# A change to a kernel

A Trainium2 kernel in raw Bass. Each change is traced through the code before it is run; then its result is given, and at the end why.

## The inputs

From the reference program:

~~~python
kernel_name = 'mk_recurrent_d2_jaxref_r8_d5fcc0'
~~~

The reference program's inputs, by name, type and shape:

~~~text
L0_attn_x: float32 [8, 256, 128]
L0_attn_W_in: float32 [256, 128]
L0_attn_W_conv: float32 [128, 1, 4]
L0_attn_b_conv: float32 [128]
L0_attn_W_xproj: float32 [32, 128]
L0_attn_W_dt: float32 [128, 128]
L0_attn_b_dt: float32 [128]
L0_attn_A_log: float32 [128, 16]
L0_attn_ln_gamma: float32 [128]
L0_attn_ln_beta: float32 [128]
L0_attn_W_out: float32 [128, 128]
L0_attn_b_out: float32 [128]
L0_ffn_Wr: float32 [128, 8]
L0_ffn_br: float32 [8]
L0_ffn_ln_g: float32 [128]
L0_ffn_ln_b: float32 [128]
L0_ffn_W1: float32 [8, 128, 512]
L0_ffn_b1: float32 [8, 512]
L0_ffn_W2: float32 [8, 512, 128]
L0_ffn_b2: float32 [8, 128]
L1_attn_in_proj_w: float32 [512, 128]
L1_attn_conv_w: float32 [256, 1, 4]
L1_attn_conv_b: float32 [256]
L1_attn_x_proj_w: float32 [192, 64]
L1_attn_dt_proj_w: float32 [256, 16]
L1_attn_dt_proj_b: float32 [256]
L1_attn_A_log: float32 [256, 16]
L1_attn_Dskip: float32 [256]
L1_attn_out_proj_w: float32 [128, 256]
L1_ffn_w_router: float32 [128, 8]
L1_ffn_w_gating: float32 [128, 8]
L1_ffn_w_gate: float32 [8, 128, 512]
L1_ffn_w_up: float32 [8, 128, 512]
L1_ffn_w_down: float32 [8, 512, 128]
~~~

## The kernel

This version passes the check below. Parts that the changes do not touch are left out, as marked.

~~~python
import concourse.bass as bass
from concourse import mybir
from contextlib import ExitStack
F32 = mybir.dt.float32
F32R = mybir.dt.float32r
ALU = mybir.AluOpType
ACT = mybir.ActivationFunctionType
AXX = mybir.AxisListType.X
B, L, D = 8, 256, 128
NB = 2
T = NB * L
PAIRS = B // NB
TT = T // 128
E, FT = 8, 4
UNITS = E * FT
N = 16
KC = 4
J1 = 2
C1 = J1 * N
Y_BANK, OUT_BANK, HID_BANK, DRIVE_BANK, UP_BANK, DX_BANK, HEAD_BANK = 0, 1, 2, 4, 5, 6, 7
RING = 4
SIX = 6
# ... lines 23 to 25 left out
LATE = 6
LAG0, LAG1 = 2, 3
SELECT_AT = FT + LAG0
GROUP = 4
GATE_TEMP = 0.1
EPS = 1e-5
V0 = dict(conv=0, bconv=4, bdt=5, alog=6, gam=22, bet=23, lng=24, lnb=25, b1=26)
# ... lines 33 to 41 stand in the diff
EXTRA = {3: "xi0", 4: "xi1", 5: "z0", 6: "z1"}
PE1 = {6: "xnT", 8: "logits", 9: "xi0a", 10: "xi0b", 13: "row0 xi1a", 14: "xi1b", 15: "cwT", 17: "dt0", 18: "z0",
       21: "row1", 22: "z1", 23: "dt1"}
ACT1 = {5: "xn", 7: "xnT", 10: "lexp", 14: "row0", 17: "cwT", 19: "dt0", 22: "row1", 25: "dt1", 27: "ln", 29: "hand xr",
        30: "dec0"}
DVE1 = {1: "stat1", 2: "var1", 4: "xn", 9: "lmax", 11: "soft1", 12: "soft2", 13: "soft3", 21: "rest0", 26: "rest1",
        29: "del0", 30: "low"}
POOL1 = {2: "var1", 21: "less0", 27: "less1"}
# ... lines 50 to 54 left out
PLACE = [k % SIX for k in range(UNITS - FT)] + [0, 1, 4, 5]
SUM_LAG0, SUM_LAG1 = 5, 4
PRODS = 2
PAIR = 4
# ... lines 59 to 65 stand in the diff
def now(slots, u):
    if isinstance(slots, dict):
        return slots.get(u, "").split()
    return [c for c, at in enumerate(slots) if at == u]
def steps(slots):
    return " ".join(slots.values()).split()
def tile_of(step):
    digits = [c for c in step if c.isdigit()]
# ... lines 74 to 81 stand in the diff
assert FIRST + steps(BETWEEN) == steps(HEAD0)
BANK0 = [s for s in steps(HEAD0) if s in "xnT xfT xin logits z onehot dt row".split()]
BANK1 = [s for s in steps(HEAD1) if s in "xnT xi0 xi1 logits z0 z1 cwT row0 dt0 row1 dt1".split()]
STREAM = [item for e in range(E) for item in ([EXTRA[e]] if e in EXTRA else []) + list(range(FT * e, FT * e + FT))]
assert len(STREAM) % HIDS == 0
def stream_bank(item):
    return HID_BANK + STREAM.index(item) % HIDS
def stream_before(item, extras):
    items = [k for k in STREAM if extras or isinstance(k, int)]
    at, bank = STREAM.index(item), stream_bank(item)
# ... lines 92 to 102 left out
        self.sem, self.per0, self.per1, self.start = sem, per0, per1, start
    def at0(self, i, n):
        return i * self.per0 + n + self.start
# ... lines 106 to 109 left out
        self.eng, self.sem, self.n = eng, sem, 0
# ... lines 111 to 114 left out
def build(nc, x, out, x1, crow, cwrow, w):
    ctx = ExitStack()
    with ctx:
        sb = lambda name, shape, dt=F32: ctx.enter_context(nc.sbuf_tensor(name, shape, dt))
        def tiles(ap):
            return ap.rearrange("p (k d) -> p k d", k=TT)
# ... lines 121 to 124 left out
        bank = [ctx.enter_context(nc.psum_tensor(f"bank{k}", [128, 512], F32)) for k in range(8)]
        brb, bout, b2 = sb("brb", [128, E]), sb("bout", [128, D]), sb("b2", [E, D])
# ... lines 127 to 135 left out
        w_out0, w_in1, w_r1, w_row1 = (part[n] for n in ("w_out0", "w_in1", "w_r1", "w_row1"))
# ... lines 137 to 147 left out
        xt, xn = sb("xt", [128, TT, D]), sb("xn", [128, TT, D])
# ... lines 149 to 157 left out
        veps_t, rstd_t = sb("veps_t", [128, TT]), sb("rstd_t", [128, TT])
        xpad = sb("xpad", [128, 1, NB, KC - 1 + L])
        xs = sb("xs", [128, J1, T])
        sz = sb("sz", [128, J1, T])
        lg, lexp = sb("lg", [128, 2 * TT, E]), sb("lexp", [128, 2 * TT, E])
        lmax, lsum, linv = sb("lmax", [128, 2 * TT]), sb("lsum", [128, 2 * TT]), sb("linv", [128, 2 * TT])
        eq, onehot, cw = sb("eq", [128, TT, E]), sb("onehot", [128, TT, E]), sb("cw", [128, TT, E])
# ... lines 165 to 169 left out
        conv, th = sp_e[:, J1 - 1:, :], sp_x[:, J1 - 1, :]
        rows = sb("rows", [96, J1, T])
        XH, XL, XR = sb("XH", [128, T], F32R), sb("XL", [128, T], F32R), sb("XR", [128, T])
        hp = sb("hp", [128, TT])
        delta = sb("delta", [128, J1, T])
        dx = bank[DX_BANK][:, :]
# ... lines 176 to 182 left out
        sg, hid = sb("sg", [128, SIX, T]), sb("hid", [128, 2, T])
        xf, XFT, ohF = tiles(sg[:, 0, :]), sg[:, 1, :], szm[0:E, 0, :]
        yT, ynT = xd, xd[:, 1, :]
        xr, so = sb("xr", [128, TT, D]), sb("so", [128, TT, D])
        yn = so
        yfT = sb("yfT", [128, T])
# ... lines 189 to 197 left out
        x_in, r_in, x_out = sig("x_in", 16, 16), sig("r_in", 16, 16), sig("x_out", 16, 16)
# ... lines 199 to 212 left out
        xh_ready, xl_ready, xr_ready, sel_ready = sig("xh_ready"), sig("xl_ready"), sig("xr_ready"), sig("sel_ready", E, 0)
        delta_ready, dx_ready = sig("delta_ready", 1, J1), sig("dx_ready", 1, J1)
        kept_ready, hp_ready = sig("kept_ready", 0, 1), sig("hp_ready", 1, 0)
        drive_ready, decay_ready = sig("drive_ready", N, C1), sig("decay_ready", N, C1)
        state_ready, state_used = sig("state_ready", N, C1), sig("state_used", N, C1)
        group_ready, summed = sig("group_ready", N // GROUP, ENTRIES), sig("summed", N // GROUP, ENTRIES)
        hid_ps, hid_ready, down_done = sig("hid_ps", UNITS, UNITS), sig("hid_ready", UNITS, UNITS, 2), sig("down_done", UNITS, UNITS, 2)
        xw_ready, silu_ready, up_ps = sig("xw_ready", 0, E), sig("silu_ready", 0, UNITS, 2), sig("up_ps", 0, UNITS, FT + 1)
        yfT_ready, yf_ps, tg_ready, g_ready = sig("yfT_ready", 0, 1), sig("yf_ps"), sig("tg_ready"), sig("g_ready", 1, 1, 2)
        yT_ready, y_ps, yn_ready, ynT_ps, ynT_ready = sig("yT_ready", 1, J1), sig("y_ps", 1, 0), sig("yn_ready", 1, 0), sig("ynT_ps", 1, 0), sig("ynT_ready", 1, 0)
        tvar_ready, trstd_ready = sig("tvar_ready", 1, 0), sig("trstd_ready", 1, 0)
        yz_ready = sig("yz_ready", 0, J1)
        s_ps, s_read, gated, out_ready = sig("s_ps"), sig("s_read", 1, 0), sig("gated"), sig("out_ready")
# ... lines 226 to 230 left out
        def use0(signal, j, step):
            return signal.sem, signal.at0(j, BANK0.index(step) + 1)
        def use1(signal, j, step):
            return signal.sem, signal.at1(j, BANK1.index(step) + 1)
        def in0(i):
            return lambda signal, n: signal.at0(i, n)
        def in1(i):
# ... lines 238 to 243 stand in the diff
            return ap.rearrange("p (k a) -> p k a", a=1).to_broadcast((128, ap.shape[1], E))
        def col0(name, k=0):
            return vec0[:, V0[name] + k:V0[name] + k + 1]
# ... lines 247 to 249 left out
        def _(sp):
# ... lines 251 to 259 left out
            def load_x(j, layer):
                at = (xn_ready.at0 if layer == 0 else xn_ready.at1)(j, 0)
                if j > 0 or layer == 1:
                    sp.wait_ge(xn_ready.sem, at)
                if layer == 1:
                    sp.wait_ge(x_out.sem, x_out.at0(j + 1, 0))
                sp.dma_start(xt[:, :, :], tokens(x if layer == 0 else x1, j)).then_inc(x_in.sem, 16)
            def load_cb0(j, c):
# ... lines 268 to 270 left out
                sp.dma_start(CB[:, c % ROWS, :, :], src.to_broadcast((128, 2, T))).then_inc(cb_in[c % ROWS].sem, 16)
# ... lines 272 to 277 left out
            def send_rows(j, layer, m):
                sp.wait_ge(*(use0(head_read, j, "row") if layer == 0 else use1(head_read, j, f"row{m}")))
                count = N if layer == 0 else 2 * N
                for k, at in enumerate((0, 64)):
                    sp.dma_start(crow[j % 2, m, k, 0:count, :], rows[at:at + count, m, :]).then_inc(rows_out.sem, 16)
                out_at = rows_out.at0 if layer == 0 else rows_out.at1
                sp.wait_ge(rows_out.sem, out_at(j, 32 * (m + 1)))
# ... lines 285 to 289 left out
            def send_mask(j):
                sp.wait_ge(*use0(head_read, j, "onehot"))
# ... lines 292 to 304 left out
            def send_out(i, layer):
                at = out_ready.at0 if layer == 0 else out_ready.at1
                sp.wait_ge(out_ready.sem, at(i, 1))
                sp.dma_start(tokens(x1 if layer == 0 else out, i), so[:, :, :]).then_inc(x_out.sem, 16)
# ... lines 309 to 314 left out
            sp.dma_start(brb[:, :], w["br0"].to_broadcast((128, E))).then_inc(br_in.sem, 16)
# ... lines 316 to 318 left out
            sp.dma_start(bout[:, :], w["b_out0"].to_broadcast((128, D))).then_inc(late_in.sem, 16)
            sp.dma_start(w_dt1[:, :], w["w_dt1"]).then_inc(late_in.sem, 16)
            sp.dma_start(later[:, :], w["later"]).then_inc(late_in.sem, 16)
            for k in range(KC):
                dst = w_cv[:, k, :] if k < KC - 1 else xw[:, 0, 0:J1 * 128]
# ... lines 324 to 334 stand in the diff
                for u in range(UNITS):
                    if u == LAG0 + 1:
                        load_mask(i, 1)
                    if u >= SELECT_AT + 1 and (u - SELECT_AT - 1) % FT == 0 and (u - SELECT_AT - 1) // FT + CWR < E:
                        load_mask(i, (u - SELECT_AT - 1) // FT + CWR)
# ... lines 340 to 350 stand in the diff
                            send_rows(i + 1, 0, 0)
                        if step == "cwT":
                            send_cw(0)
                        if step in ("row0", "row1"):
                            send_rows(0, 1, int(step[3]))
                    for c in now(CHUNKS0, u - 1):
                        if c + ROWS < N:
# ... lines 358 to 365 left out
            for i in range(PAIRS):
                last = i == PAIRS - 1
# ... lines 368 to 402 left out
        def _(dve):
# ... lines 404 to 410 left out
            def row_sums(src):
                for k in range(TT):
                    last = v.bn_stats(stats[:, k, :], src[:, k, :])
                step(last)
            def variance(var, var_sig):
                v.memset(idle[:, :], 0.0)
                for k in range(TT):
                    last = v.bn_aggr(mv[:, k, :], stats[:, k, :])
                step(last)
                v.tensor_scalar(var[:, :], mv[:, :, 1], EPS, None, ALU.add).then_inc(var_sig.sem, 1)
            def normalise(dst, src, root, ready):
                for k in range(TT):
                    last = v.tensor_scalar(dst[:, k, :], src[:, k, :], mv[:, k, 0:1], root[:, k:k + 1], ALU.subtract, ALU.mult)
                last.then_inc(ready.sem, 1)
# ... lines 425 to 436 left out
            def head0(name, j):
# ... lines 438 to 477 left out
                if name == "zx":
                    dve.wait_ge(*use0(head_ps, j, "z"))
                    dve.wait_ge(xs_ready.sem, xs_ready.at0(j, 1))
                    v.tensor_tensor(xs[:, 1, :], xs[:, 0, :], bank[HEAD_BANK][:, :], ALU.mult).then_inc(head_read.sem, 1)
# ... lines 482 to 486 left out
            def select(i, e):
# ... lines 488 to 493 left out
                v.copy_predicated(yfT[:, :], cwb[:, e % CWR, :].bitcast(mybir.dt.int32), bank[out_bank(e)][:, :]).then_inc(sel_ready.sem, 1)
            def form_delta(at, m, tiles_, decayed):
# ... lines 496 to 498 left out
                v.tensor_tensor(delta[:, m, :], sp_x[:, m, :], sp_l[:, m, :], ALU.add).then_inc(delta_ready.sem, 1)
            def form_dx(at, m, u, drives):
                dve.wait_ge(delta_ready.sem, at(delta_ready, m + 1))
                dve.wait_ge(drive_ready.sem, at(drive_ready, drives))
                v.tensor_tensor(dx, delta[:, m, :], xs[:, u, :], ALU.mult).then_inc(dx_ready.sem, 1)
            def form_drive(at, c, m, tiles_):
# ... lines 505 to 507 left out
                v.tensor_tensor(drive, dx, CB[:, c % ROWS, 1, :], ALU.mult).then_inc(drive_ready.sem, 1)
            def scan(at, c):
                dve.wait_ge(decay_ready.sem, at(decay_ready, c + 1))
                dve.wait_ge(drive_ready.sem, at(drive_ready, c + 1))
# ... lines 512 to 517 stand in the diff
                    low0(i)
                if chunks:
                    for c in now(CHUNKS0, u - 1):
                        scan(at, c)
                if late:
                    late(u)
                if units and u >= SELECT_AT and (u - SELECT_AT) % FT == 0:
                    select(i, (u - SELECT_AT) // FT)
                if u == 0 and chunks:
                    form_delta(at, 0, 1, at(decay_ready, 0))
                    form_dx(at, 0, 1, 0)
# ... lines 529 to 575 stand in the diff
                m = tile_of(name)
                if name == "stat1":
                    dve.wait_ge(x_in.sem, x_in.at1(j, 16))
                    row_sums(xt)
                if name == "var1":
                    variance(veps, var_ready)
                if name == "xn":
                    dve.wait_ge(xn_ready.sem, xn_ready.at1(j, 0))
                    dve.wait_ge(rstd_ready.sem, rstd_ready.at1(j, 1))
                    v.scalar_tensor_tensor(out=shift[:, :], in0=mv[:, :, 0], scalar=-1.0, in1=rstd[:, :],
                                           op0=ALU.mult, op1=ALU.mult).then_inc(shift_ready.sem, 1)
                if name == "lmax":
                    dve.wait_ge(*use1(head_ps, j, "logits"))
                    lps = bank[HEAD_BANK][:, 0:2 * TT * E].rearrange("p (k e) -> p k e", e=E)
                    step(v.tensor_reduce(lmax[:, :], lps, AXX, ALU.max))
                    v.tensor_tensor(lg[:, :, :], lps, over_e(lmax[:, :]), ALU.subtract).then_inc(head_read.sem, 1)
# ... lines 592 to 600 left out
                if name == "soft3":
                    step(v.reciprocal(linv[:, 0:TT], lsum[:, 0:TT]))
                    v.tensor_tensor(cw[:, :, :], cw[:, :, :], over_e(linv[:, 0:TT]), ALU.mult).then_inc(choice_ready.sem, 1)
# ... lines 604 to 653 left out
            def late1(i, u):
# ... lines 655 to 658 left out
                if u == 5:
                    dve.wait_ge(tg_ready.sem, tg_ready.at1(i, 1))
                    v.scalar_tensor_tensor(out=g[:, :, :], in0=tg[:, :, :], scalar=1.0, in1=tiles(bank[HEAD_BANK][:, :]),
                                           op0=ALU.add, op1=ALU.mult).then_inc(g_ready.sem, 1)
                if u == 5:
                    dve.wait_ge(g_ready.sem, g_ready.at1(i, 1))
                    dve.wait_ge(s_ps.sem, s_ps.at1(i, 1))
                    dve.wait_ge(x_out.sem, x_out.at1(i, 0))
                    v.tensor_tensor(so[:, :, :], g[:, :, :], tiles(bank[Y_BANK][:, :]), ALU.mult).then_inc(gated.sem, 1)
# ... lines 668 to 674 left out
            for name in FIRST:
                if name == "xnT":
                    dve.wait_ge(setup_act.sem, setup_act.at0(0, 1))
                    v.tensor_scalar(negA0[:, :], negA0[:, :], -1.0, None, ALU.mult).then_inc(setup_dve.sem, 1)
                    v.tensor_scalar(negA1[:, :], negA1[:, :], -1.0, None, ALU.mult).then_inc(setup_dve.sem, 1)
                    v.tensor_scalar(vec0[:, 0:KC + 1], vec0[:, 0:KC + 1], 0.5, None, ALU.mult).then_inc(setup_dve.sem, 1)
# ... lines 681 to 684 left out
                if name in SPLIT_AFTER:
                    split_low(SPLIT_AFTER.index(name))
            for u in range(LATE + BEHIND):
                if u < LATE:
                    slot0(0, u, chunks=False)
                for name in now(BETWEEN, u):
                    head0(name, 0)
                if u >= BEHIND:
# ... lines 693 to 705 stand in the diff
                for u in range(LATE, UNITS):
                    slot1(i, u, head1, i + 1)
                for u in range(LATE):
                    slot1(i + 1, u, late=lambda u: late1(i, u))
            for u in range(LATE, UNITS):
# ... lines 711 to 714 left out
        def _(pool):
# ... lines 716 to 726 left out
            def head0(name, j):
                if name in ("var1", "var2"):
                    root(veps, rstd, var_ready.at0(j, int(name[3])), var_ready, rstd_ready)
                if name == "less":
                    log_less(0, sp_c_ready.at0(j, 1))
            def head1(name, j):
# ... lines 733 to 754 left out
            def multiply(at, c, per_chunk):
# ... lines 756 to 759 left out
                if c % GROUP == 0:
                    pool.wait_ge(summed.sem, at(summed, max(q - 1, 0)))
# ... lines 762 to 773 left out
            def fold_conv():
# ... lines 775 to 777 left out
                for k in range(KC - 1):
                    p.tensor_tensor(w_cv[:, k, :], w_cv[:, k, :], w_x, ALU.mult).then_inc(cv_step.sem, 1)
                pool.wait_ge(cv_step.sem, cv_step.at0(0, KC - 1))
                p.tensor_tensor(w_x, w_x, xw[:, 0, 0:J1 * 128], ALU.mult).then_inc(cv_ready.sem, 1)
            def slot0(i, u, head=None, j=None, late=None, units=True, chunks=True):
                if chunks:
                    for c in now(CHUNKS0, u - 1):
# ... lines 785 to 801 stand in the diff
                    pool.wait_ge(xr_ready.sem, xr_ready.at1(i, 1))
                pool.wait_ge(cw_in[e % CWR].sem, cw_in[e % CWR].at1(i, 16 * (e // CWR + 1)))
                pool.wait_ge(up_ps.sem, up_ps.at1(i, FT * (e - 1)))
                p.tensor_tensor(xw[:, e % 2, :], XR[:, :], cwb[:, e % CWR, :], ALU.mult).then_inc(xw_ready.sem, 1)
            def slot1(i, u, head=None, j=None, late=None):
                if u == 0 and late is first_late:
# ... lines 808 to 816 left out
                if u == LATE + 2:
# ... lines 818 to 821 left out
                    p.tensor_tensor(delta[:, 1, :], sp_x[:, 1, :], sp_l[:, 1, :], ALU.add).then_inc(delta_ready.sem, 1)
                if u == FINISH_Y0 + 1:
                    pool.wait_ge(yT_ready.sem, yT_ready.at1(i, 1))
                    pool.wait_ge(kept_ready.sem, kept_ready.at1(i, 1))
                    p.tensor_tensor(yT[:, 0, :], yT[:, 0, :], szm[:, 0, :], ALU.mult).then_inc(yz_ready.sem, 1)
# ... lines 827 to 837 left out
            for name in FIRST:
                head0(name, 0)
            for u in range(LATE + BEHIND):
                if u < LATE:
                    slot0(0, u, chunks=False)
                for name in now(BETWEEN, u):
                    head0(name, 0)
# ... lines 845 to 857 stand in the diff
                for u in range(LATE, UNITS):
                    slot1(i, u, head1, i + 1)
                for u in range(LATE):
                    slot1(i + 1, u, late=lambda u: late1(i, u))
            for u in range(LATE, UNITS):
# ... lines 863 to 866 left out
        def _(act):
# ... lines 868 to 874 left out
            def first_tap(m, col, at_pad, at_delta):
                act.wait_ge(*at_pad)
                act.wait_ge(delta_ready.sem, at_delta)
                a.activation(by_batch(conv[:, m, :]), xpad[:, m, :, 0:L], ACT.Identity, bias=col("bconv", m),
                             scale=col("conv", KC * m)).then_inc(tap_ready.sem, 1)
# ... lines 880 to 887 left out
            def head0(name, j):
                if name == "xnT":
                    act.wait_ge(*use0(head_ps, j, "xnT"))
                    act.wait_ge(xr_ready.sem, xr_ready.at0(j, 0))
                    a.activation(XNT, by_batch(hb[:, :]), ACT.Copy).then_inc(head_read.sem, 1)
                if name == "xfT":
                    act.wait_ge(*use0(head_ps, j, "xfT"))
                    act.wait_ge(xl_ready.sem, xl_ready.at0(j, 0))
                    a.activation(XFT[:, :], hb[:, :], ACT.Identity, bias=col0("lnb"), scale=col0("lng")).then_inc(head_read.sem, 1)
                if name == "xin":
                    act.wait_ge(*use0(head_ps, j, "xin"))
                    a.activation(xpad[:, 0, :, KC - 1:], by_batch(hb[:, :]), ACT.Copy).then_inc(head_read.sem, 1)
                    first_tap(0, col0, use0(head_read, j, "xin"), delta_ready.at0(j, 0))
                if name == "lexp":
                    act.wait_ge(*use0(head_read, j, "logits"))
                    a.activation(lexp[:, 0:TT, :], lg[:, 0:TT, :], ACT.Exp).then_inc(lexp_ready.sem, 1)
                if name == "th":
                    act.wait_ge(conv_ready.sem, conv_ready.at0(j, 1))
                    act.wait_ge(sp_l_ready.sem, sp_l_ready.at0(j, 0))
                    a.activation(th[:, :], conv[:, 0, :], ACT.Tanh).then_inc(th_ready.sem, 1)
                if name == "dt":
                    act.wait_ge(*use0(head_ps, j, "dt"))
                    softplus(0, col0("bdt"), sp_x_ready.at0(j, 0), delta_ready.at0(j, 0), sp_l_ready.at0(j, 0))
                if name == "ln":
                    act.wait_ge(sp_c_ready.sem, sp_c_ready.at0(j, 1))
                    a.activation(sp_l[:, 0, :], sp_u[:, 0, :], ACT.Ln).then_inc(sp_l_ready.sem, 1)
                    a.activation(warm[:, :], ones[:, :], ACT.Exp)
                if name == "row":
                    act.wait_ge(*use0(head_ps, j, "row"))
                    act.wait_ge(rows_out.sem, rows_out.at0(j, 0))
                    a.activation(rows[:, 0, :], hb[0:96, :], ACT.Copy).then_inc(head_read.sem, 1)
                if name == "onehot":
                    act.wait_ge(*use0(head_ps, j, "onehot"))
                    act.wait_ge(cw_out.sem, cw_out.at0(j, 0))
                    a.activation(ohT[:, :], hb[0:E, :], ACT.Copy).then_inc(head_read.sem, 1)
            def head1(name, j):
                m = tile_of(name)
                if name == "xn":
# ... lines 926 to 928 left out
                    for k in range(TT):
                        last = a.activation(xn[:, k, :], xt[:, k, :], ACT.Identity, bias=shift[:, k:k + 1], scale=rstd[:, k:k + 1])
# ... lines 931 to 983 left out
            def keep(i):
# ... lines 985 to 990 left out
                a.activation(szm[:, :, :], sz[:, :, :], ACT.Copy, scale=0.5).then_inc(kept_ready.sem, 1)
            def exponential(at, c, m, negA, free):
                act.wait_ge(delta_ready.sem, at(delta_ready, m + 1))
                act.wait_ge(state_ready.sem, at(state_ready, free))
                a.activation(by_batch(decay[:, PLACE[c], :])[:, :, 1:], by_batch(delta[:, m, :])[:, :, 1:], ACT.Exp,
                             scale=negA[:, c:c + 1]).then_inc(decay_ready.sem, 1)
# ... lines 997 to 1000 left out
            def rectify(i, u):
                act.wait_ge(hid_ps.sem, hid_ps.at0(i, u + 1))
                act.wait_ge(down_done.sem, down_done.at0(i, u - 1))
                a.activation(hid[:, u % 2, :], bank[HID_BANK + u % HIDS][:, :], ACT.Relu, bias=col0("b1", u)).then_inc(hid_ready.sem, 1)
            def slot0(i, u, head=None, j=None, late=None, units=True, chunks=True):
                if u == 0 and units:
                    hand_over0(i)
                    if late:
                        late(u)
                if units:
                    rectify(i, u)
                if u == 0 and chunks:
                    for c in range(RING - 2):
                        form_decay0(i, c)
                if chunks:
                    for c in now(CHUNKS0, u):
                        if c + RING - 2 < N:
                            form_decay0(i, c + RING - 2)
                if u > 0 and late:
# ... lines 1020 to 1034 stand in the diff
                act.wait_ge(hid_ready.sem, hid_ready.at1(i, freed(u, i)))
                a.activation(sg[:, PLACE[u], :], bank[stream_bank(u)][:, :], ACT.Silu).then_inc(silu_ready.sem, 1)
            def slot1(i, u, head=None, j=None, late=None):
                e = u // FT
                if u == 0 and late is first_late:
# ... lines 1040 to 1059 left out
            def late1(i, u):
                if u == 2:
                    act.wait_ge(down_done.sem, down_done.at1(i, UNITS))
                    a.activation(yfT[:, :], bank[OUT_BANK][:, :], ACT.Copy).then_inc(yfT_ready.sem, 1)
                if u == 4:
                    act.wait_ge(yf_ps.sem, yf_ps.at1(i, 1))
                    a.activation(tg[:, :, :], tiles(bank[HEAD_BANK][:, :]), ACT.Tanh, scale=0.5).then_inc(tg_ready.sem, 1)
# ... lines 1067 to 1069 left out
            a.activation(negA1[:, :], vec1[:, V1["alog"]:V1["alog"] + J1 * N], ACT.Exp).then_inc(setup_act.sem, 1)
            for name in FIRST:
# ... lines 1072 to 1074 left out
                if name in SPLIT_AFTER:
                    split_high(SPLIT_AFTER.index(name))
            for u in range(LATE + BEHIND):
                if u < LATE:
                    slot0(0, u, chunks=False)
                for name in now(BETWEEN, u):
                    head0(name, 0)
                if u >= BEHIND:
# ... lines 1083 to 1095 stand in the diff
                for u in range(LATE, UNITS):
                    slot1(i, u, head1, i + 1)
                for u in range(LATE):
                    slot1(i + 1, u, late=lambda u: late1(i, u))
            for u in range(LATE, UNITS):
# ... lines 1101 to 1104 left out
        def _(pe):
            t = nc.tensor
            hb = bank[HEAD_BANK]
            def transposes(dst, src, done):
                for k in range(TT):
                    last = t.transpose(dst[:, 128 * k:128 * k + 128], src(k), ident[:, :])
                last.then_inc(done.sem, 1)
# ... lines 1112 to 1114 left out
            def head0(name, j):
                if name not in BANK0:
                    return
                pe.wait_ge(head_read.sem, head_read.at0(j, BANK0.index(name)))
                if name == "xnT":
                    pe.wait_ge(g_ready.sem, g_ready.at0(j, -1))
                    pe.wait_ge(xn_ready.sem, xn_ready.at0(j, 1))
                    transposes(hb, lambda k: xn[:, k, :], head_ps)
                if name == "xfT":
                    pe.wait_ge(xf_ready.sem, xf_ready.at0(j, 1))
                    transposes(hb, lambda k: xf[:, k, :], head_ps)
                if name == "xin":
                    head_product(128, w_in0[:, 0:D], XNT)
                if name == "logits":
                    for k in range(TT):
                        last = t.matmul(hb[:, E * k:E * k + E], xn_tile(k), w_r0[:, :], start=True, stop=True)
                    last.then_inc(head_ps.sem, 1)
                if name == "z":
                    head_product(128, w_in0[:, D:2 * D], XNT)
                if name == "onehot":
                    pe.wait_ge(choice_ready.sem, choice_ready.at0(j, 1))
                    for k in range(TT):
                        last = t.transpose(hb[0:E, 128 * k:128 * k + 128], onehot[:, k, :], ident[:, :])
                    last.then_inc(head_ps.sem, 1)
                if name == "dt":
                    head_product(128, w_dt0[:, :], xs[:, 1, :])
                if name == "row":
                    head_product(96, w_row0[:, :], xs[:, 1, :])
# ... lines 1143 to 1161 left out
            def head1(name, j):
# ... lines 1163 to 1186 left out
                if name == "logits":
                    for k in range(2 * TT):
                        kind, tile = k // TT, k % TT
                        last = t.matmul(hb[:, E * k:E * k + E], xn_tile(tile),
                                        w_r1[:, E * kind:E * kind + E], start=True, stop=True)
                    last.then_inc(head_ps.sem, 1)
                if name == "cwT":
                    pe.wait_ge(choice_ready.sem, choice_ready.at1(j, 1))
                    for k in range(TT):
                        last = t.transpose(hb[0:E, 128 * k:128 * k + 128], cw[:, k, :], ident[:, :])
# ... lines 1197 to 1218 left out
            def sum_group(at, q):
# ... lines 1220 to 1223 left out
                t.matmul(bank[Y_BANK][:, :], ident[:, :], product[:, q % 2, :], start=(q == 0), stop=(q == N // GROUP - 1)).then_inc(summed.sem, 1)
# ... lines 1225 to 1237 left out
            def gate1(i, u):
# ... lines 1239 to 1250 left out
                three_passes(bank[stream_bank(u)][:, :], e, f, True).then_inc(hid_ps.sem, 1)
            def down0(i, u):
                e, f = u // FT, u % FT
                if f == 0:
                    pe.wait_ge(wd_in[e].sem, wd_in[e].at0(0, 16))
# ... lines 1256 to 1261 stand in the diff
                    late(u)
                hidden0(i, u)
                if u > 0 and late:
                    late(u)
                if u >= LAG0:
# ... lines 1267 to 1294 stand in the diff
                    pe.wait_ge(sel_ready.sem, sel_ready.at0(i, E))
                    pe.wait_ge(ohF_ready.sem, ohF_ready.at0(i, 1))
                    pe.wait_ge(head_read.sem, head_read.at0(PAIRS, 0) + len(BANK1) if i is PAIRS - 1 else head_read.at0(i + 2, 0))
                    for k in range(TT):
                        here = slice(128 * k, 128 * k + 128)
                        t.matmul(hb[:, here], yfT[:, here], ident[:, :], start=True, stop=False)
                        last = t.matmul(hb[:, here], ohF[:, here], b2[:, :], start=False, stop=True)
                    last.then_inc(yf_ps.sem, 1)
            def up1(i, u):
# ... lines 1304 to 1310 left out
                t.matmul(bank[UP_BANK][:, :], wu[:, e, 128 * f:128 * f + 128], xw[:, e % 2, :], start=True, stop=True).then_inc(up_ps.sem, 1)
# ... lines 1312 to 1349 left out
            def late1(i, u):
# ... lines 1351 to 1358 left out
                if u == 4:
                    pe.wait_ge(yz_ready.sem, yz_ready.at1(i, J1))
                    for k in range(TT):
                        for m in range(J1):
                            last = t.matmul(bank[Y_BANK][:, 128 * k:128 * k + 128], yT[:, m, 128 * k:128 * k + 128], w_out1[:, m, :],
                                            start=(m == 0), stop=(m == J1 - 1))
                    last.then_inc(s_ps.sem, 1)
            pe.wait_ge(early_in.sem, early_in.at0(0, 16))
            for name in FIRST:
                head0(name, 0)
            pe.wait_ge(late_in.sem, late_in.at0(0, 16 * 4))
            for u in range(LATE):
# ... lines 1371 to 1383 stand in the diff
                for u in range(LATE, UNITS):
                    slot1(i, u, head1, i + 1)
                for u in range(LATE):
                    slot1(i + 1, u, late=lambda u: late1(i, u))
            for u in range(LATE, UNITS):
# ... lines 1389 to 1457 left out
~~~

## The check

Each version is built for the chip and then run in the instruction-level simulator with its race detector on. The run must end, and the outputs must be finite and agree with the reference within bounds. A version can fail by a data race, a semaphore race, a deadlock, NaN or inf, wrong values, a read of memory that it has not written, or a refusal by the build. The simulator fills memory that was never written with NaN and refuses most reads of bytes that still belong to an earlier tile.

## Change 1, to the kernel above

~~~diff
--- before.py
+++ after.py
@@ -33,9 +33,14 @@
 V0_COLS = 26 + UNITS
 V1 = dict(conv=0, bconv=8, bdt=10, alog=12, dskip=44)
 V1_COLS = 46
-HEAD0 = {6: "stat1", 7: "var1", 9: "xn", 10: "stat2", 11: "xnT var2", 12: "xin", 13: "logits xf tap1", 14: "lmax tap2",
-         15: "lexp xfT tap3", 16: "th pick", 17: "xs prob", 18: "onehot", 19: "z", 20: "zx", 22: "dt", 23: "row", 24: "rest",
-         25: "less ln"}
+HEAD0 = {1: "stat1", 2: "var1", 4: "xn", 5: "stat2", 7: "xnT var2", 9: "xin", 10: "tap1", 11: "logits tap2",
+         12: "lmax xf tap3", 13: "lexp xfT", 14: "th", 15: "xs pick prob", 16: "z", 17: "zx", 18: "dt", 20: "row",
+         21: "rest", 22: "less", 23: "ln onehot"}
+PE0 = {7: "xnT", 9: "xin", 11: "logits", 13: "xfT", 15: "z", 18: "dt", 20: "row", 22: "onehot"}
+ACT0 = {8: "xnT", 10: "xin", 13: "lexp", 14: "xfT th", 19: "dt", 21: "row", 23: "onehot", 24: "ln"}
+DVE0 = {1: "stat1", 2: "var1", 4: "xn", 5: "stat2", 7: "var2", 9: "xf", 11: "tap1", 12: "lmax tap2", 13: "tap3", 14: "prob",
+        15: "pick", 16: "xs", 17: "zx", 22: "rest"}
+POOL0 = {2: "var1", 7: "var2", 23: "less"}
 HEAD1 = {6: "stat1", 7: "var1", 9: "xn", 11: "xnT", 12: "logits", 13: "lmax", 14: "lexp xi0 xs0",
          16: "row0", 17: "soft1 xi1 xs1", 19: "soft2", 20: "soft3", 21: "cwT", 22: "dt0", 23: "z0 sz0 rest0",
          24: "row1 less0", 25: "z1 sz1", 26: "dt1", 27: "rest1", 28: "less1", 29: "ln xr", 30: "del0", 31: "dec0"}
@@ -59,7 +64,10 @@
 ENTRIES = C1 // PAIR
 SUMS1 = [max(CHUNKS1[PAIR * e + PAIR - 1] + SUM_LAG1, LATE + 1) for e in range(ENTRIES)]
 FINISH_Y0 = CHUNKS1[N - 1] + SUM_LAG1 + 1
-TAIL0 = {27: "y", 28: "yn1", 29: "yn2", 30: "yn", 31: "ynT s"}
+DVE_TAIL0 = {27: "y", 29: "yn1 yn2", 31: "yn"}
+PE_TAIL0 = {28: "y"}
+DVE_LATE0 = {1: "ynT", 3: "s"}
+PE_LATE0 = {0: "yn", 2: "s"}
 EARLY = dict(ident=128, vec0=V0_COLS, w_in0=2 * D, w_r0=E, w_dt0=D, w_row0=96, iota=TT * E, vec1=V1_COLS)
 LATER = dict(w_out0=D, w_in1=2 * J1 * 128, w_r1=2 * E, w_row1=J1 * 96, w_out1=J1 * D)
 SETUP_DVE = 13
@@ -74,8 +82,8 @@
     return int(digits[0]) if digits else 0
 def sums(chunks, lag, u):
     return [q for q in range(len(chunks) // GROUP) if chunks[GROUP * q + GROUP - 1] + lag == u]
-FIRST = steps(HEAD0)[:steps(HEAD0).index("onehot") + 1]
-BETWEEN = {0: "z zx", 1: "dt", 2: "row rest", 3: "less ln"}
+FIRST = steps(HEAD0)[:steps(HEAD0).index("z")]
+BETWEEN = {0: "z zx", 1: "dt", 2: "row rest", 3: "less ln onehot"}
 SPLIT_AFTER = ["xfT", "prob"]
 SPLIT_SLOTS = [0, 1, 5, 7, 8, 9]
 BEHIND = 4
@@ -238,6 +246,10 @@
             return lambda signal, n: signal.at1(i, n)
         def extra_bank(j, name):
             return bank[HEAD_BANK if first_pair(j) else stream_bank(name)][:, :]
+        def gate_tile(i):
+            return tg if i == PAIRS - 1 else tiles(sg[:, 2, :])
+        def gate_at(i):
+            return 4 if i == PAIRS - 1 else 6
         def first_pair(j):
             return isinstance(j, int) and j == 0
         def over_e(ap):
@@ -324,11 +336,13 @@
                 sp.dma_start(dst, w["conv1"][k:k + 1, :].to_broadcast((128, J1 * 128))).then_inc(cv_in.sem, 16)
             for e in range(E):
                 load_wd(e, w["W2"][e])
+            load_x(1, 0)
+            send_rows(0, 0, 0)
             send_mask(0)
-            send_rows(0, 0, 0)
             for i in range(PAIRS):
                 last = i == PAIRS - 1
-                load_x(0 if last else i + 1, int(last))
+                if last:
+                    load_x(0, 1)
                 for c in range(ROWS):
                     load_cb0(i, c)
                 load_mask(i, 0)
@@ -340,11 +354,13 @@
                     if i == 0 and u >= UNITS - E:
                         sp.wait_ge(wl_ready.sem, wl_ready.at0(0, E))
                         sp.dma_start(wu[:, u - (UNITS - E), :], w["Wu"][u - (UNITS - E)]).then_inc(wu_in.sem, 16)
-                    if u == LATE:
+                    if u == LATE and i + 2 < PAIRS:
+                        load_x(i + 2, 0)
+                    if u == LATE + 2:
                         if i > 0:
                             send_out(i - 1, 0)
                         load_residual(i, 0)
-                    for step in now(HEAD1 if last else HEAD0, u):
+                    for step in now(HEAD1 if last else ACT0, u):
                         if step == "onehot":
                             send_mask(i + 1)
                         if step == "row":
@@ -512,6 +528,26 @@
                 dve.wait_ge(state_used.sem, at(state_used, max(c - RING + 1, 0)))
                 v.tensor_tensor_scan(state[:, c % RING, :], decay[:, PLACE[c], :], drive, 0.0,
                                      ALU.mult, ALU.add).then_inc(state_ready.sem, 1)
+            def tail(i, name):
+                if name == "y":
+                    dve.wait_ge(summed.sem, summed.at0(i, N // GROUP))
+                    v.tensor_tensor(yT[:, 0, :], XR[:, :], bank[Y_BANK][:, :], ALU.add).then_inc(yT_ready.sem, 1)
+                if name == "yn1":
+                    dve.wait_ge(y_ps.sem, y_ps.at0(i, 1))
+                    row_sums(tiles(bank[Y_BANK][:, :]))
+                if name == "yn2":
+                    variance(veps_t, tvar_ready)
+                if name == "yn":
+                    dve.wait_ge(x_out.sem, x_out.at0(i, 0))
+                    dve.wait_ge(trstd_ready.sem, trstd_ready.at0(i, 1))
+                    normalise(yn, tiles(bank[Y_BANK][:, :]), rstd_t, yn_ready)
+                if name == "ynT":
+                    dve.wait_ge(ynT_ps.sem, ynT_ps.at0(i, 1))
+                    v.tensor_scalar(ynT, bank[Y_BANK][:, :], col0("gam"), col0("bet"), ALU.mult, ALU.add).then_inc(ynT_ready.sem, 1)
+                if name == "s":
+                    dve.wait_ge(s_ps.sem, s_ps.at0(i, 1))
+                    bo = bout[:, :].rearrange("p (a d) -> p a d", a=1).to_broadcast((128, TT, D))
+                    v.tensor_tensor(so[:, :, :], tiles(bank[Y_BANK][:, :]), bo, ALU.add).then_inc(s_read.sem, 1)
             def slot0(i, u, head=None, j=None, late=None, units=True, chunks=True):
                 at = in0(i)
                 if u == 0 and units:
@@ -529,47 +565,34 @@
                 if chunks:
                     for c in now(CHUNKS0, u):
                         form_drive(at, c, 0, 1)
-                if u == LATE:
+                if u == LATE + 3:
                     dve.wait_ge(yf_ps.sem, yf_ps.at0(i, 0))
                     v.tensor_copy(ohF[:, :], ohT[:, :]).then_inc(ohF_ready.sem, 1)
                     v.tensor_scalar(hp[:, :], linv[:, 0:TT], 0.5, None, ALU.mult).then_inc(hp_ready.sem, 1)
                 if head is head1 and u % FT == FT - 1 and u // FT >= 1:
                     split_low(E + u // FT - 1)
-                for name in now(TAIL0, u):
-                    if name == "y":
-                        dve.wait_ge(summed.sem, summed.at0(i, N // GROUP))
-                        v.tensor_tensor(yT[:, 0, :], XR[:, :], bank[Y_BANK][:, :], ALU.add).then_inc(yT_ready.sem, 1)
-                    if name == "yn1":
-                        dve.wait_ge(y_ps.sem, y_ps.at0(i, 1))
-                        row_sums(tiles(bank[Y_BANK][:, :]))
-                    if name == "yn2":
-                        variance(veps_t, tvar_ready)
-                    if name == "yn":
-                        dve.wait_ge(x_out.sem, x_out.at0(i, 0))
-                        dve.wait_ge(trstd_ready.sem, trstd_ready.at0(i, 1))
-                        normalise(yn, tiles(bank[Y_BANK][:, :]), rstd_t, yn_ready)
-                    if name == "ynT":
-                        dve.wait_ge(ynT_ps.sem, ynT_ps.at0(i, 1))
-                        v.tensor_scalar(ynT, dx, col0("gam"), col0("bet"), ALU.mult, ALU.add).then_inc(ynT_ready.sem, 1)
-                    if name == "s":
-                        dve.wait_ge(s_ps.sem, s_ps.at0(i, 1))
-                        bo = bout[:, :].rearrange("p (a d) -> p a d", a=1).to_broadcast((128, TT, D))
-                        v.tensor_tensor(so[:, :, :], tiles(bank[Y_BANK][:, :]), bo, ALU.add).then_inc(s_read.sem, 1)
-                if head:
-                    for name in now(HEAD0 if head is head0 else HEAD1, u):
+                for name in now(DVE_TAIL0, u):
+                    tail(i, name)
+                if i + 1 < PAIRS and units:
+                    for name in now(DVE0, u):
+                        head0(name, i + 1)
+                elif head:
+                    for name in now(HEAD1, u):
                         head(name, j)
             def late0(i, u):
+                for name in now(DVE_LATE0, u):
+                    tail(i, name)
                 if u == LAG0:
                     select(i, E - 1)
-                if u == 4:
+                if u == gate_at(i):
                     dve.wait_ge(tg_ready.sem, tg_ready.at0(i, 1))
-                    v.scalar_tensor_tensor(out=g[:, :, :], in0=tg[:, :, :], scalar=1.0, in1=tiles(bank[HEAD_BANK][:, :]),
+                    v.scalar_tensor_tensor(out=gate_tile(i)[:, :, :], in0=gate_tile(i)[:, :, :], scalar=1.0, in1=tiles(bank[HEAD_BANK][:, :]),
                                            op0=ALU.add, op1=ALU.mult).then_inc(g_ready.sem, 1)
-                if u == 5:
+                if u == gate_at(i) + 1:
                     dve.wait_ge(g_ready.sem, g_ready.at0(i, 1))
                     dve.wait_ge(s_read.sem, s_read.at0(i, 1))
                     for k in range(TT):
-                        last = v.scalar_tensor_tensor(out=so[:, k, :], in0=g[:, k, :], scalar=hp[:, k:k + 1], in1=so[:, k, :],
+                        last = v.scalar_tensor_tensor(out=so[:, k, :], in0=gate_tile(i)[:, k, :], scalar=hp[:, k:k + 1], in1=so[:, k, :],
                                                       op0=ALU.mult, op1=ALU.mult)
                     last.then_inc(gated.sem, 1)
             def head1(name, j):
@@ -693,13 +716,11 @@
                     slot0(0, u - BEHIND, units=False)
                 if u in SPLIT_SLOTS:
                     split_low(len(SPLIT_AFTER) + SPLIT_SLOTS.index(u))
-            for i in range(PAIRS - 1):
-                for u in range(LATE, UNITS):
-                    slot0(i, u, head0, i + 1)
-                for u in range(LATE):
-                    slot0(i + 1, u, late=lambda u: late0(i, u))
             for u in range(LATE, UNITS):
-                slot0(PAIRS - 1, u, head1, 0)
+                slot0(0, u)
+            for i in range(1, PAIRS):
+                for u in range(UNITS):
+                    slot0(i, u, head1 if i == PAIRS - 1 and u >= LATE else None, 0, late=lambda u: late0(i - 1, u))
             for u in range(LATE):
                 slot1(0, u, late=first_late)
             for i in range(PAIRS - 1):
@@ -785,17 +806,20 @@
                         multiply(in0(i), c, 16)
                 if late:
                     late(u)
-                if "yn2" in now(TAIL0, u):
+                if "yn2" in now(DVE_TAIL0, u):
                     root(veps_t, rstd_t, tvar_ready.at0(i, 1), tvar_ready, trstd_ready)
-                if head:
-                    for name in now(HEAD0 if head is head0 else HEAD1, u):
+                if i + 1 < PAIRS and units:
+                    for name in now(POOL0, u):
+                        head0(name, i + 1)
+                elif head:
+                    for name in now(HEAD1, u):
                         head(name, j)
             def add_residual(i, at):
                 pool.wait_ge(gated.sem, at(gated, 1))
                 pool.wait_ge(r_in.sem, at(r_in, 16))
                 p.tensor_tensor(so[:, :, :], so[:, :, :], xr[:, :, :], ALU.add).then_inc(out_ready.sem, 1)
             def late0(i, u):
-                if u == 5:
+                if u == gate_at(i) + 1:
                     add_residual(i, in0(i))
             def weigh_tokens(i, e):
                 if e == 0:
@@ -845,13 +869,11 @@
                 if u >= BEHIND:
                     slot0(0, u - BEHIND, units=False)
             fold_conv()
-            for i in range(PAIRS - 1):
-                for u in range(LATE, UNITS):
-                    slot0(i, u, head0, i + 1)
-                for u in range(LATE):
-                    slot0(i + 1, u, late=lambda u: late0(i, u))
             for u in range(LATE, UNITS):
-                slot0(PAIRS - 1, u, head1, 0)
+                slot0(0, u)
+            for i in range(1, PAIRS):
+                for u in range(UNITS):
+                    slot0(i, u, head1 if i == PAIRS - 1 and u >= LATE else None, 0, late=lambda u: late0(i - 1, u))
             for u in range(LATE):
                 slot1(0, u, late=first_late)
             for i in range(PAIRS - 1):
@@ -1020,15 +1042,18 @@
                     late(u)
                 if head is head1 and u % FT == FT - 1 and u // FT >= 1:
                     split_high(E + u // FT - 1)
-                if head:
-                    for name in now(HEAD0 if head is head0 else HEAD1, u):
+                if i + 1 < PAIRS and units:
+                    for name in now(ACT0, u):
+                        head0(name, i + 1)
+                elif head:
+                    for name in now(HEAD1, u):
                         head(name, j)
             def late0(i, u):
                 if u == 3:
                     act.wait_ge(yf_ps.sem, yf_ps.at0(i, 1))
                     act.wait_ge(hp_ready.sem, hp_ready.at0(i, 1))
                     for k in range(TT):
-                        last = a.activation(tg[:, k, :], bank[HEAD_BANK][:, 128 * k:128 * k + 128], ACT.Tanh, scale=hp[:, k:k + 1])
+                        last = a.activation(gate_tile(i)[:, k, :], bank[HEAD_BANK][:, 128 * k:128 * k + 128], ACT.Tanh, scale=hp[:, k:k + 1])
                     last.then_inc(tg_ready.sem, 1)
             def silu(i, u):
                 act.wait_ge(hid_ps.sem, hid_ps.at1(i, u + 1))
@@ -1083,13 +1108,11 @@
                     slot0(0, u - BEHIND, units=False)
                 if u in SPLIT_SLOTS:
                     split_high(len(SPLIT_AFTER) + SPLIT_SLOTS.index(u))
-            for i in range(PAIRS - 1):
-                for u in range(LATE, UNITS):
-                    slot0(i, u, head0, i + 1)
-                for u in range(LATE):
-                    slot0(i + 1, u, late=lambda u: late0(i, u))
             for u in range(LATE, UNITS):
-                slot0(PAIRS - 1, u, head1, 0)
+                slot0(0, u)
+            for i in range(1, PAIRS):
+                for u in range(UNITS):
+                    slot0(i, u, head1 if i == PAIRS - 1 and u >= LATE else None, 0, late=lambda u: late0(i - 1, u))
             for u in range(LATE):
                 slot1(0, u, late=first_late)
             for i in range(PAIRS - 1):
@@ -1256,6 +1279,19 @@
                     pe.wait_ge(sel_ready.sem, sel_ready.at0(i, e - 1))
                 pe.wait_ge(hid_ready.sem, hid_ready.at0(i, u + 1))
                 t.matmul(bank[out_bank(e)][:, :], wd[:, u, :], hid[:, u % 2, :], start=(f == 0), stop=(f == FT - 1)).then_inc(down_done.sem, 1)
+            def tail(i, name):
+                if name == "y":
+                    pe.wait_ge(yT_ready.sem, yT_ready.at0(i, 1))
+                    transposes(bank[Y_BANK], lambda k: yT[:, 0, 128 * k:128 * k + 128], y_ps)
+                if name == "yn":
+                    pe.wait_ge(yn_ready.sem, yn_ready.at0(i, 1))
+                    transposes(bank[Y_BANK], lambda k: yn[:, k, :], ynT_ps)
+                if name == "s":
+                    pe.wait_ge(ynT_ready.sem, ynT_ready.at0(i, 1))
+                    for k in range(TT):
+                        last = t.matmul(bank[Y_BANK][:, 128 * k:128 * k + 128], ynT[:, 128 * k:128 * k + 128], w_out0[:, :],
+                                        start=True, stop=True)
+                    last.then_inc(s_ps.sem, 1)
             def slot0(i, u, head=None, j=None, late=None, units=True, chunks=True):
                 at = in0(i)
                 if u == 0 and late:
@@ -1267,28 +1303,21 @@
                     down0(i, u - LAG0)
                 for q in sums(CHUNKS0, SUM_LAG0, u):
                     sum_group(at, q)
-                for name in now(TAIL0, u):
-                    if name == "y":
-                        pe.wait_ge(yT_ready.sem, yT_ready.at0(i, 1))
-                        transposes(bank[Y_BANK], lambda k: yT[:, 0, 128 * k:128 * k + 128], y_ps)
-                    if name == "yn":
-                        pe.wait_ge(yn_ready.sem, yn_ready.at0(i, 1))
-                        pe.wait_ge(drive_ready.sem, drive_ready.at0(i, N))
-                        transposes(bank[DX_BANK], lambda k: yn[:, k, :], ynT_ps)
-                    if name == "s":
-                        pe.wait_ge(ynT_ready.sem, ynT_ready.at0(i, 1))
-                        for k in range(TT):
-                            last = t.matmul(bank[Y_BANK][:, 128 * k:128 * k + 128], ynT[:, 128 * k:128 * k + 128], w_out0[:, :],
-                                            start=True, stop=True)
-                        last.then_inc(s_ps.sem, 1)
-                if head:
-                    for name in now(HEAD0 if head is head0 else HEAD1, u):
+                for name in now(PE_TAIL0, u):
+                    tail(i, name)
+                if i + 1 < PAIRS and units:
+                    for name in now(PE0, u):
+                        head0(name, i + 1)
+                elif head:
+                    for name in now(HEAD1, u):
                         head(name, j)
             def transpose_mixture(at, last_read):
                 pe.wait_ge(yfT_ready.sem, at(yfT_ready, 1))
                 pe.wait_ge(head_read.sem, last_read)
                 transposes(hb, lambda k: yfT[:, 128 * k:128 * k + 128], yf_ps)
             def late0(i, u):
+                for name in now(PE_LATE0, u):
+                    tail(i, name)
                 if u < LAG0:
                     down0(i, UNITS - LAG0 + u)
                 if u == 3:
@@ -1371,13 +1400,11 @@
                 slot0(0, u, chunks=False)
                 for name in now(BETWEEN, u):
                     head0(name, 0)
-            for i in range(PAIRS - 1):
-                for u in range(LATE, UNITS):
-                    slot0(i, u, head0, i + 1)
-                for u in range(LATE):
-                    slot0(i + 1, u, late=lambda u: late0(i, u))
             for u in range(LATE, UNITS):
-                slot0(PAIRS - 1, u, head1, 0)
+                slot0(0, u)
+            for i in range(1, PAIRS):
+                for u in range(UNITS):
+                    slot0(i, u, head1 if i == PAIRS - 1 and u >= LATE else None, 0, late=lambda u: late0(i - 1, u))
             for u in range(LATE):
                 slot1(0, u, late=lambda u: late0(PAIRS - 1, u))
             for i in range(PAIRS - 1):
~~~

### Trace

1. The diff, in order.
- Tables: `HEAD0` is reordered and `PE0`, `ACT0`, `DVE0`, `POOL0` added. `TAIL0` becomes `DVE_TAIL0`, `PE_TAIL0`, `DVE_LATE0`, `PE_LATE0`. `FIRST` stops before "z", and `BETWEEN` gains "onehot".
- `gate_tile(i)`: `tg` for pair 3, `sg[:, 2, :]` otherwise. `gate_at`: 4 or 6.
- SP: `load_x(1, 0)` goes first, then rows, then mask. `load_x(i + 2, 0)` is at slot 6, `send_out` and `load_residual` at slot 8.
- DVE: a `tail` function, with ynT now read from Y_BANK instead of DX_BANK. The ohF/hp step moves from slot 6 to 9, and the gate runs in place.
- Pool, ACT, PE: per-engine tables. `late` is passed for all slots of pairs 1..3.
- PE `tail`: the yn transposes go to Y_BANK, and the `drive_ready` wait is removed.

2. Does the assert hold? `HEAD0` from "z" on reads z, zx, dt, row, rest, less, ln, onehot. `BETWEEN` spells the same, so `FIRST + steps(BETWEEN) == steps(HEAD0)`. `SPLIT_AFTER` names xfT and prob, both inside `FIRST`.

3. HEAD_BANK order. `BANK0` becomes xnT, xin, logits, xfT, z, dt, row, onehot. `PE0` issues at 7, 9, 11, 13, 15, 18, 20, 22, the same order. Readers: ACT xnT 8, ACT xin 10, DVE lmax 12, ACT xfT 14, DVE zx 17, ACT dt 19, row 21, onehot 23. Each PE step waits for `head_read.at0(j, BANK0.index(name))`, so the reader of step n increments before step n+1 writes. ACT has lexp at 13, which needs lmax (DVE 12). No reader sits behind a step that needs a later one.

4. Cross-engine cycle at startup? SP `load_x(1, 0)` needs one `xn_ready`, given by pair 0 in `FIRST`. DVE slot 1 then does stat1 of pair 1, and Pool slot 2 does its root. SP `send_rows(0,0,0)` needs "row" (BETWEEN 2), and `send_mask(0)` needs "onehot" (BETWEEN 3). ACT does ln before onehot; ln, like Pool "less" in the same slot, needs DVE "rest" of slot 2. None of these needs a CB row or a mask. The chunk work that needs CB starts at u = 4 of that loop. No cycle appears.

5. Does DVE read ohT in pair 0 before ACT writes it? Formerly onehot preceded z in `BANK0`, so zx ordered it; now onehot is last. The copy at slot 9 waits only for `yf_ps.at0(i, 0)`. Before it, DVE runs `select(i, 0)` at slot 6, which reads `cwb`. That mask is loaded after `send_mask`, which waits for `use0(head_read, j, "onehot")`. The waits of `select` are left out, but its data cannot be there before ohT was written. The reverse direction: ACT rewrites ohT after PE's onehot, which waits for `choice_ready` of the next pair, given by DVE after slot 9. Ordered.

6. hp and linv. For pair i, hp is written at slot 9. The previous pair's users are ACT tanh (slot 3, closed by `tg_ready` at 6) and DVE at slot 7. linv of pair i+1 comes from prob or pick at 14 or 15, after hp read it. For pair 3 the gate is at slots 4 and 5 of `slot1(0, ..)`, and soft3 is long past. The move to slot 9 fits `gate_at` 6.

7. `sg[:, 2, :]`. Layer 0 names only `sg[:, 0]` (xf) and `sg[:, 1]` (XFT); decay is its own name, its allocation unseen. ACT writes slot 2 at slot 3 of pair i+1 after `hp_ready.at0(i, 1)`, incremented by DVE at slot 9 of pair i. The preceding gate reader is DVE slot 7 of pair i, so it is earlier on the same in-order engine. The in-place op waits for `tg_ready`, the next for `g_ready`. Silu in layer 1 is a full pair later.

8. HEAD_BANK against the later gate. The mixture is written at PE slot 3, after `head_read.at0(i + 2, 0)`, i.e. all eight steps of pair i+1. The next xnT (PE slot 7) waits for `g_ready.at0(j, -1)` with j = i+2, which covers pair i's gate at DVE slot 6. For the first head1 step, xnT needs xn of head1, which needs `shift_ready`, produced by DVE at slot 9, after the gate of pair 2 at slot 6.

9. Y_BANK chain for pair i:
- DVE y 27 reads the sums, `yT_ready`; PE y 28 overwrites.
- DVE yn1, yn2 at 29 and yn at 31, then `yn_ready`.
- PE yn at slot 0 waits for it; DVE ynT at 1, `ynT_ready`.
- PE s at 2; DVE s at 3, `s_read`.
Each write follows the semaphore of the previous reader, so no PSUM collision arises inside the chain. The removed `drive_ready` wait protected only DX_BANK, which the tail no longer touches. This also frees DX_BANK for `form_dx` at slot 0.

10. Does the next pair's `sum_group` q = 0 overwrite Y_BANK before DVE's s read? Its waits are left out, and so is `CHUNKS0`. It issues at `CHUNKS0[3] + 5` and its product needs the scan of chunk 3, on DVE in slot `CHUNKS0[3] + 1`. If that slot is 4 or more, s at slot 3 precedes it on DVE. Sixteen chunks must end by slot 22 to have sums by 27, so a chunk 3 that early would be unusual. Open but probably ordered. In layer 1, `SUMS1` is at least 7.

11. stats and mv. Tail at 29..31; the next stat1 is at slot 1, var1 at 2. xf at 9 reads mv after var2 at 7. No interleaving, and the order comes from waits: ynT at slot 1 waits for `ynT_ps`, behind yn's read of mv, ahead of the next stat1 and var1. Head1's mv use is done by slot 9, before 29.

12. so, xr. yn at 31 waits for `x_out.at0(i, 0)`, i.e. all earlier sends; `send_out(i-1)` is at slot 8. s overwrites so after `ynT_ps`, so PE has read yn. Residual i is loaded after `send_out(i-1)` waited for `out_ready`, so xr is free. Pool adds at slot 7, and its own var2 follows; DVE's gate at 7 depends on nothing from that Pool step.

13. xt. `load_x(i + 2, 0)` at slot 6 waits for `xn_ready.at0(i + 2, 0)`, met by xn of pair i+1 at slot 4 of pair i. `load_x(0, 1)` waits for all four layer-0 xn.

14. xd[:, 1] and ohF at the layer boundary. ynT of pair 3 is written at slot 1 of `slot1(0, ..)` and read at PE slot 2. `keep` writes szm, which holds ohF, read by PE at slot 3, so `keep` has to come later than the ynT use as well; its waits are left out.

15. Weighing. Every printed chain closes. Riskiest is the late ynT/s use of Y_BANK up to slot 3 of the next pair; inside the chain `ynT_ready` and `s_read` close it, and towards the next sums only DVE program order through chunk 3 is inferable. The forecast is that the version passes, with a data race as the residual risk.

Verdict before the run: it passes the check (chance of passing: 77 in 100).

### Result

The version passed the check. It also gave the right result on a Trainium2 chip.

## Why change 1 passed

A near version failed with a data race:

~~~text
RaceCondition: Single-core race (core 0)
WRITE(yfT) without proper synchronization with prior op WRITE(yfT) which is DVE instruction #209, but this WRITE is only synchronized with DVE instructions through #207.
Prior Instruction I-1347 : DVE TensorScalarPtr wait:S[tg_ready]>=2 out=[dt.float32@yfT_set:[[512, 128], [1, 512]]] in=[dt.float32@yfT_set:[[512, 128], [1, 512]], 1, dt.float32@bank7_set:[[512, 128], [1, 512]]] op0=AluOpType.add reverse0=False op1=AluOpType.mult reverse1=False apply_transpose=False is_tensor_scalar_addr=False is_scalar_tensor_tensor=True is_tensor_tensor_scan=False negate_second_output=False  update:S[g_ready]++1
[cut]
~~~

From that version to this one:

~~~diff
--- before.py
+++ after.py
@@ -247,4 +247,6 @@
         def extra_bank(j, name):
             return bank[HEAD_BANK if first_pair(j) else stream_bank(name)][:, :]
+        def gate_tile(i):
+            return tg if i == PAIRS - 1 else tiles(sg[:, 2, :])
         def gate_at(i):
             return 4 if i == PAIRS - 1 else 6
@@ -564,5 +566,5 @@
                     for c in now(CHUNKS0, u):
                         form_drive(at, c, 0, 1)
-                if u == LATE:
+                if u == LATE + 3:
                     dve.wait_ge(yf_ps.sem, yf_ps.at0(i, 0))
                     v.tensor_copy(ohF[:, :], ohT[:, :]).then_inc(ohF_ready.sem, 1)
@@ -585,5 +587,5 @@
                 if u == gate_at(i):
                     dve.wait_ge(tg_ready.sem, tg_ready.at0(i, 1))
-                    v.scalar_tensor_tensor(out=g[:, :, :], in0=tg[:, :, :], scalar=1.0, in1=tiles(bank[HEAD_BANK][:, :]),
+                    v.scalar_tensor_tensor(out=gate_tile(i)[:, :, :], in0=gate_tile(i)[:, :, :], scalar=1.0, in1=tiles(bank[HEAD_BANK][:, :]),
                                            op0=ALU.add, op1=ALU.mult).then_inc(g_ready.sem, 1)
                 if u == gate_at(i) + 1:
@@ -591,5 +593,5 @@
                     dve.wait_ge(s_read.sem, s_read.at0(i, 1))
                     for k in range(TT):
-                        last = v.scalar_tensor_tensor(out=so[:, k, :], in0=g[:, k, :], scalar=hp[:, k:k + 1], in1=so[:, k, :],
+                        last = v.scalar_tensor_tensor(out=so[:, k, :], in0=gate_tile(i)[:, k, :], scalar=hp[:, k:k + 1], in1=so[:, k, :],
                                                       op0=ALU.mult, op1=ALU.mult)
                     last.then_inc(gated.sem, 1)
@@ -1052,5 +1054,5 @@
                     act.wait_ge(hp_ready.sem, hp_ready.at0(i, 1))
                     for k in range(TT):
-                        last = a.activation(tg[:, k, :], bank[HEAD_BANK][:, 128 * k:128 * k + 128], ACT.Tanh, scale=hp[:, k:k + 1])
+                        last = a.activation(gate_tile(i)[:, k, :], bank[HEAD_BANK][:, 128 * k:128 * k + 128], ACT.Tanh, scale=hp[:, k:k + 1])
                     last.then_inc(tg_ready.sem, 1)
             def silu(i, u):
~~~

The easiest place to break was the gate held across the start of the next pair. For pairs 0 to 2, `gate_at` puts its two DVE steps at slots 6 and 7. `select(i, 0)` runs at `SELECT_AT` = 6 and writes `yfT` by `copy_predicated`.

In the near version the gate used `tg` and `g`. The message gives that instruction `yfT_set` as both input and output, so both names lie on the bytes of `yfT`. Its `tg_ready`>=2 is pair 0's gate, which runs inside pair 1. The second write is not named; it is likely `select(1, 0)`, later in the same slot. The message says it was ordered with DVE only through #207, not #209. By the skill page on VectorE, same-engine order does not make a read-after-write safe; that this write pair needs a wait is the checker's rule, from the message. Even ordered, the slot 7 step would read overwritten values (not run).

`tiles(sg[:, 2, :])` removes the overlap. Pair 3 keeps `tg`, but at slots 4 and 5 with no layer 0 `select` after it; layer 1 writes `yfT` much later.

`hp` had a second conflict: written at `LATE` = 6, it would replace the previous pair's value before slot 7 read it. `LATE + 3` = 9 closes that. This fault alone was not run.

The trace in hindsight. The forecast was right. Steps 6 and 7 decided it: `hp` is rewritten at slot 9 after its reader at 7, and in layer 0 `sg[:, 2, :]` is rewritten only behind `hp_ready`, which DVE raises after that reader. The trace never asked what `tg` shares bytes with or why pairs 0 to 2 need another tile, so the overlap with `select` at slot 6 is missing; the definition of `tg` is left out, and only the message shows it. Steps 5, 10 and 14 rested on left-out waits, and step 10 also guessed at `CHUNKS0`; step 7 left the allocation of `decay` open. The simulator pass settles these for the checker. The separate chip run gave the right result but proves no ordering.

To carry over. When a step that holds a temporary moves to a later slot, list every write to the bytes under that temporary, aliases included, and to its scalar operands such as `hp`, between the old slot and the new last read.
